# Score and value matmuls of the kept-token attention recast as 64 by 64 array tiles, with the value product issued key block by key block

A Trainium2 kernel in Tile, reviewed for correctness before it was run.

## The reference

~~~python
import numpy as np
import jax
import jax.numpy as jnp
def _softmax(x, axis=-1):
    return jax.nn.softmax(x, axis=axis)
def _gelu(x):
    return jax.nn.gelu(x, approximate=True)
def _silu(x):
    return jax.nn.silu(x)
def _sigmoid(x):
    return jax.nn.sigmoid(x)
def _layernorm(x, axis=-1, eps=1e-05):
    m = jnp.mean(x, axis=axis, keepdims=True)
    v = jnp.var(x, axis=axis, keepdims=True)
    return (x - m) / jnp.sqrt(v + eps)
def _scatter_add(tgt, idx, src, axis=0):
    return tgt.at[idx].add(src)
def _segment_sum(src, seg, n):
    return jax.ops.segment_sum(src, seg, n)
kernel_name = 'mk_cond_resid_d1_seqx_r2_c37050'
def setup_inputs(seed: int=0):
    np.random.seed(seed)
    _w = jnp.asarray
    def _rec_inputs():
        import jax
        import jax.numpy as jnp
        _rk = jax.random.key(seed)
        x = 7.22e-05 + 1 * jax.random.normal(jax.random.fold_in(_rk, 1), (8, 512, 1024), jnp.float32)
        _lenS = 512 - jax.random.randint(jax.random.fold_in(_rk, 7), (8,), 0, max(1, 512 // 4) + 1, jnp.int32)
        _lenS2 = 512 - jax.random.randint(jax.random.fold_in(_rk, 8), (8,), 0, max(1, 512 // 4) + 1, jnp.int32)
        cond_2048 = jax.random.bernoulli(jax.random.fold_in(_rk, 11), 0.5063, (8, 1024)).astype(jnp.float32)
        return (x, cond_2048)
    x, cond_2048 = _rec_inputs()
    def _L0_cond_setup():
        import jax, jax.numpy as jnp
        import numpy as np
        NH = 8
        NEG = -1e+30
        key = jax.random.key(seed)
        k1, k2, k3, k4 = jax.random.split(key, 4)
        B, D, T = (4, 512, 1024)
        x = jax.random.normal(k1, (B, D, T), dtype=jnp.float32)
        mask = jax.random.randint(k2, (B, T), 0, 2).astype(jnp.float32)
        lim = float(np.sqrt(6.0 / (D + D)))
        Wq = jax.random.uniform(k3, (D, D), dtype=jnp.float32, minval=-lim, maxval=lim)
        Wo = jax.random.uniform(k4, (D, D), dtype=jnp.float32, minval=-lim, maxval=lim)
        return {'x': x, 'mask': mask, 'Wq': Wq, 'Wo': Wo}
    _L0_cond_all = _L0_cond_setup()
    _L0_cond_in = {k: v for k, v in _L0_cond_all.items() if k in ('Wq', 'Wo')}
    del _L0_cond_all
    return {'x': x, 'cond_2048': cond_2048, 'L0_cond_Wq': _L0_cond_in['Wq'], 'L0_cond_Wo': _L0_cond_in['Wo']}
def reference(x, cond_2048, L0_cond_Wq, L0_cond_Wo):
    import jax
    import jax.numpy as jnp
    def _L0_cond_ref(x, mask, Wq, Wo):
        import jax, jax.numpy as jnp
        import numpy as np
        NH = 8
        NEG = -1e+30
        B, D, T = x.shape
        dk = D // NH
        scale = 1.0 / jnp.sqrt(jnp.asarray(dk, x.dtype))
        xt = jnp.transpose(x, (0, 2, 1))
        q = xt @ Wq.T
        qh = q.reshape(B, T, NH, dk).transpose(0, 2, 1, 3)
        scores = scale * jnp.einsum('bhqd,bhkd->bhqk', qh, qh)
        cmask = mask[:, None, None, :]
        rmask = mask[:, None, :, None]
        logits = (scores * cmask + (1.0 - cmask) * NEG) * rmask
        attn = jax.nn.softmax(logits, axis=-1)
        ctx = jnp.einsum('bhqk,bhkd->bhqd', attn, qh)
        ctx = ctx.transpose(0, 2, 1, 3).reshape(B, T, D)
        out = ctx @ Wo.T
        return jnp.transpose(out, (0, 2, 1))
    x = x + _L0_cond_ref(x, cond_2048, L0_cond_Wq, L0_cond_Wo)
    return x
_drawn_inputs = setup_inputs
def setup_inputs(seed=0):
    import zlib
    import numpy as np
    out = dict(_drawn_inputs(seed))
    spreads = {}
    factors = {}
    for name, (base, spread) in spreads.items():
        noise = np.random.default_rng([zlib.crc32(name.encode()), seed]).standard_normal(out[name].shape)
        drawn = base * np.exp(spread * noise) if base else spread * noise
        out[name] = jnp.asarray(drawn.astype(out[name].dtype))
    for name, factor in factors.items():
        out[name] = (out[name] * factor).astype(out[name].dtype)
    return out
~~~

## The kernel before

This version passed the check below.

Parts that the change does not touch are left out, as marked.

~~~python
import math
from collections import deque
from contextlib import ExitStack
import concourse.bass as bass
import concourse.tile as tile
from concourse import mybir
from concourse.masks import make_identity
from concourse._compat import with_exitstack
F32 = mybir.dt.float32
I32 = mybir.dt.int32
AF = mybir.ActivationFunctionType
ALU = mybir.AluOpType
AX = mybir.AxisListType
PSUM = bass.MemoryType.PSUM
DRAM = bass.MemoryType.DRAM
NH = 8
NEG = -1e30
BIG = 3.0e38
Q = 32
ENGINES = [getattr(mybir.EngineType, e) for e in ("PE", "Activation", "DVE", "Pool", "SP")]
SHORT = 544
LONG = 576
TINY = 1e-26
@with_exitstack
def attention_of_all_tokens(ctx, tc, x, mask, out, ident, wqT, woT):
    nc = tc.nc
    B, D, T = x.shape
    P = 128
    DK = D // NH
    SCALE = 1.0 / math.sqrt(DK)
    ND = D // P
    NT = T // P
    NB = 512
    NN = T // NB
    G = NB // P
    A = P // Q
    sb = ctx.enter_context(tc.tile_pool(name="gsb", bufs=2))
    ps = ctx.enter_context(tc.tile_pool(name="gps", bufs=2, space=PSUM))
    dr = ctx.enter_context(tc.tile_pool(name="gdr", bufs=2, space=DRAM))
    def bank(name):
        return ps.tile([P, NB], F32, tag="t", name=name, bufs=4)
    xs, cqs, ncs, npens = {}, {}, {}, {}
    def load_batch(b):
        xs[b] = []
        for c in range(ND):
            xt = sb.tile([P, T], F32, tag="x", name=f"x_{b}_{c}", bufs=ND)
            nc.sync.dma_start(xt, x[b, c * P : (c + 1) * P, :])
            xs[b].append(xt)
    def load_mask(b):
        cq = sb.tile([P, NT], F32, tag="cq", name=f"cq_{b}")
        with nc.allow_non_contiguous_dma(reason="a column of the mask"):
            nc.sync.dma_start(cq, mask[b].rearrange("(t p) -> p t", p=P))
        n = sb.tile([P, NB], F32, tag="nc", name=f"nc_{b}")
# ... lines 54 to 59 left out
        npen = sb.tile([P, T], F32, tag="npen", name=f"npen_{b}")
# ... lines 61 to 64 left out
    def prep_tasks(b, pr):
        nm = f"{b}_{pr}"
        qT = sb.tile([P, T], F32, tag="qT", name=f"qT_{nm}", bufs=1)
        def project(n):
# ... lines 69 to 81 left out
            for h in range(2):
                rows = slice(h * DK, (h + 1) * DK)
                q2 = sb.tile([P, T], F32, tag="q2", name=f"q2_{nm}_{h}", bufs=3)
# ... lines 85 to 87 left out
                k2 = sb.tile([P, NB], F32, tag="k2", name=f"k2_{nm}_{h}", bufs=3)
                nc.gpsimd.tensor_tensor(k2, q2[:, 0:NB], ncs[b], ALU.mult)
                q2s[b, pr, h], k2s[b, pr, h] = q2, k2
        def values():
            v = sb.tile([P, T], F32, tag="v", name=f"v_{nm}", bufs=1)
# ... lines 93 to 95 left out
            vds[b, pr] = dr.tile([P, T], F32, tag="vd", name=f"vd_{nm}", bufs=3)
# ... lines 97 to 99 left out
    def spread(b, pr, h):
        if (b, pr) not in vds:
            return
        v4 = sb.tile([P, DK, T // Q], F32, tag="v4", name=f"v4_{b}_{pr}_{h}", bufs=2)
# ... lines 104 to 110 left out
    def scores(u):
# ... lines 112 to 114 left out
        s = ps.tile([P, T], F32, tag="s", name=f"s_{nm}")
# ... lines 116 to 124 left out
        if c == 0:
            sums[b, pr, h] = sb.tile([P, NT], F32, tag="sum", name=f"sum_{nm}")
            rs[b, pr, h] = sb.tile([P, T // Q, NT, Q], F32, tag="r", name=f"r_{nm}")
        e = sb.tile([P, T], F32, tag="e", name=f"e_{nm}", bufs=3)
        least = sb.tile([P, 1], F32, tag="least", name=f"least_{nm}", bufs=4)
# ... lines 130 to 135 left out
        es[u] = e
    def turn(u):
        b, pr, h, c = u
        nc.vector.transpose(
            rs[b, pr, h][:, :, c, :], es.pop(u).rearrange("p (b j) -> p b j", j=Q)
        )
    def invert(head):
        ris[head] = sb.tile([P, NT], F32, tag="ri", name="ri_%d_%d_%d" % head)
        nc.vector.reciprocal(ris[head], sums.pop(head))
    def shares(head):
# ... lines 146 to 150 left out
        rt = sb.tile([NT, P], F32, tag="rt", name=f"rt_{nm}")
        nc.scalar.copy(rt, pt[:NT, :P])
        row = dr.tile([NT, P], F32, tag="row", name=f"row_{nm}")
        nc.sync.dma_start(row, rt)
        if h == 0:
            rbs[b, pr] = sb.tile([P, T], F32, tag="rb", name=f"rb_{nm}", bufs=1)
# ... lines 157 to 160 left out
    def attend(head, part):
# ... lines 162 to 181 left out
        if h == 0:
            tes[b, pr] = [
                sb.tile([P, NT, A, Q], F32, tag=f"te{m}", name=f"te{m}_{nm}", bufs=1)
                for m in range(2)
            ]
            cTs[b, pr] = [
                sb.tile([P, NB], F32, tag="cT", name=f"cT_{nm}_{n}", bufs=10) for n in range(NN)
# ... lines 189 to 208 left out
    def output(b, ec, n):
        nm = f"{b}_{ec}_{n}"
        cols = slice(n * NB, (n + 1) * NB)
        xr = sb.tile([P, NB], F32, tag="xr", name=f"xr_{nm}")
# ... lines 213 to 222 left out
        o = sb.tile([P, NB], F32, tag="o", name=f"o_{nm}")
# ... lines 224 to 271 left out
def attention_of_kept_tokens(ctx, tc, x, mask, wq, wo, out, ident, wqT, woT, verdict, flag):
    nc = tc.nc
    B, D, T = x.shape
    P = 128
    DK = D // NH
    SCALE = 1.0 / math.sqrt(DK)
    ND = D // P
    NT = T // P
    NB = 512
    NN = T // NB
    G = NB // P
    A = P // Q
    NQ = 4
    NC = -(-LONG // P)
    LAST = NC - 1
    LP = LAST * P
    W = NC * P
    assert LP < SHORT < LONG == LP + DK and DK == P // 2
    NK = KH = END = 0
    sizes, places = [], []
    def fit_to(n):
        nonlocal NK, KH, END
        NK, KH, END = n, n // 2, n - LP
# ... lines 295 to 297 left out
    sb = ctx.enter_context(tc.tile_pool(name="fsb", bufs=2))
    ps = ctx.enter_context(tc.tile_pool(name="fps", bufs=2, space=PSUM))
    dr = ctx.enter_context(tc.tile_pool(name="fdr", bufs=2, space=DRAM))
    keep = ctx.enter_context(tc.tile_pool(name="keep", bufs=1))
    count = keep.tile([P, LONG], F32, name="count")
    zero = keep.tile([1, D], F32, name="zero")
    quadrant = keep.tile([P, A], F32, name="quadrant")
    within = keep.tile([P, Q], F32, name="within")
    key = keep.tile([P, NC], F32, name="key")
    kept = keep.tile([P, B], F32, name="kept")
    origin = keep.tile([P, B, NT], I32, name="origin")
    placed = keep.tile([P, B, NT], F32, name="placed")
    block_origin = keep.tile([P, B, NT], I32, name="block_origin")
    pads = keep.tile([P, B, NC], F32, name="pads")
    pens = keep.tile([P, B, NC], F32, name="pens")
    low = keep.tile([P, 2, LAST], F32, name="low")
    lowest = keep.tile([P, DK], F32, name="lowest")
    sums = [keep.tile([P, 2, LAST], F32, name=f"sums_{i}") for i in range(2)]
    ends = [keep.tile([P, 2], F32, name=f"ends_{i}") for i in range(2)]
    rings = [keep.tile([P, W], F32, name=f"qT_{i}") for i in range(4)]
    lacks = keep.tile([P, B], F32, name="lacks")
    ris = [keep.tile([P, Q], F32, name=f"ris_{i}") for i in range(2)]
    homes = [keep.tile([B * NT, P], F32, name=f"home_{i}") for i in range(2)]
    seen = {}
    ranks = dr.tile([B * NT, P], F32, name="ranks", bufs=1)
    def bank(name):
        return ps.tile([P, NB], F32, tag="t", name=name, bufs=4)
# ... lines 325 to 327 left out
    def load_piece(b, i, queue=None):
# ... lines 329 to 331 left out
        if d == 0:
            xs[b].append(sb.tile([P, ND, NB], F32, tag="x", name=f"x_{b}_{r}", bufs=NN))
# ... lines 334 to 340 left out
    def queries_of(b):
        parts[b] = sb.tile([P, KH], F32, tag="part", name=f"part_{b}")
# ... lines 343 to 351 left out
    def turn_first(i):
# ... lines 353 to 356 left out
        if i == 0:
            xds[0] = dr.tile([T + 1, D], F32, tag="xd_0", name="xd_0", bufs=1)
            nc.sync.dma_start(xds[0][T : T + 1, :], zero)
        tag = "oc" if i < NC else "xin"
        xt = sb.tile([P, D], F32, tag=tag, name=f"xt_0_{i}", bufs=NC)
# ... lines 362 to 366 left out
    def mean_first():
        xbars[0] = keep.tile([P, ND, NN], F32, name="xbar_0")
        for r in range(NN):
            nc.vector.tensor_reduce(xbars[0][:, :, r], xs[0][r], axis=AX.X, op=ALU.add)
    def turn(b, i):
        n = T // NQ
        r, at = divmod(i * n, NB)
        if i == 0:
            xds[b] = dr.tile([T + 1, D], F32, tag="xd", name=f"xd_{b}")
            nc.sync.dma_start(xds[b][T : T + 1, :], zero)
        xt = sb.tile([P, n // Q, P], F32, tag="xt", name=f"xt_{b}_{i}", bufs=2)
# ... lines 378 to 388 left out
    def add_features(b, i):
        r, d = divmod(i, ND)
        if i == 0:
            xbars[b] = sb.tile([P, ND, NN], F32, tag="xbar", name=f"xbar_{b}")
        junk = sb.tile([P, NB], F32, tag="junka", name=f"junka_{b}_{i}", bufs=1)
        nc.scalar.activation(junk, xs[b][r][:, d, :], AF.Copy, accum_out=xbars[b][:, d, r : r + 1])
    def mean_of(b):
        total = sb.tile([P, ND], F32, tag="total", name=f"total_{b}")
        nc.vector.tensor_tensor(total, xbars[b][:, :, 0], xbars[b][:, :, 1], ALU.add)
        xmeans[b] = sb.tile([P, ND, A], F32, tag="mean", name=f"mean_{b}")
# ... lines 399 to 404 left out
    def place_ranks(b):
        rank = sb.tile([P, T], F32, tag="rank", name=f"rank_{b}", bufs=1)
        found = sb.tile([P, NC], F32, tag="found", name=f"found_{b}")
        if b:
            source = sb.tile([P, NC], I32, tag="source", name=f"source_{b}")
        else:
            source = keep.tile([P, NC], I32, name="source_0")
# ... lines 412 to 418 left out
    def search(b, i):
        rank, found, source = searches[b]
        junk = sb.tile([P, T], F32, tag="junk", name=f"junk_{b}_{i}", bufs=1)
# ... lines 422 to 429 left out
    def gather(b, i):
# ... lines 431 to 433 left out
        xin = sb.tile([P, D], F32, tag="xin", name=f"xin_{b}_{i}", bufs=NC)
# ... lines 435 to 441 left out
    def collect(b, i):
# ... lines 443 to 445 left out
        for d in range(ND):
            nc.tensor.transpose(
                pt[:, d * n : (d + 1) * n], xin[:n, d * P : (d + 1) * P], ident[:n, :n]
            )
        m = min(n, NK - 1 - i * P)
        nc.scalar.copy(
            xcs[b][:, :, i * P : i * P + m],
            pt[:, : ND * n].rearrange("p (d n) -> p d n", d=ND)[:, :, :m],
        )
    def put_mean(b):
        xcs[b] = sb.tile([P, ND, NK], F32, tag="xc", name=f"xc_{b}", bufs=1)
        pm = bank(f"mean_{b}")
        for d in range(ND):
            nc.tensor.matmul(
                pm[d * Q : (d + 1) * Q, :A], within, xmeans[b][:, d, :], start=True, stop=True
            )
        nc.scalar.mul(xcs[b][:, :, NK - 1], pm[:, :A], 1.0 / T)
    qTs, vs, tops, biases = {}, {}, {}, {}
    def project(pair, hf):
        b, pr = pair
        nm = f"{b}_{pr}"
        if hf == 0:
            qTs[pair] = rings[pr % 4]
        qT = qTs[pair]
        cols = slice(hf * KH, (hf + 1) * KH)
        pq = bank(f"pq_{nm}_{hf}")
        for d in range(ND):
            nc.tensor.matmul(
                pq[:, :KH],
                wqT[:, d, pr * P : (pr + 1) * P],
                xcs[b][:, d, cols],
                start=(d == 0),
                stop=(d == ND - 1),
            )
        n = KH - hf
        nc.scalar.copy(qT[:, hf * KH : hf * KH + n], pq[:, :n])
        if hf == 1:
            nc.scalar.copy(
                qT[:, NK:W].rearrange("p (r k) -> p r k", k=END),
                pq[:, KH - END : KH].unsqueeze(1).to_broadcast([P, (W - NK) // END, END]),
            )
    turned = {}
    def turn_values(pair):
        nm = "%d_%d" % pair
        qT = qTs[pair]
        turned[pair] = []
        for at, n in ((0, LAST), (LAST, 1)):
            pt = bank(f"v_{nm}_{at}")
            for i in range(n):
                c = at + i
                nc.tensor.transpose(
                    pt[:, i * P : (i + 1) * P], qT[:, c * P : (c + 1) * P], ident
                )
            turned[pair].append((at, n, pt))
    def copy_values(pair):
        v = sb.tile([P, NC, P], F32, tag="v", name="v_%d_%d" % pair, bufs=4)
        for at, n, pt in turned.pop(pair):
            nc.scalar.copy(
                v[:, at : at + n, :], pt[:, : n * P].rearrange("p (c d) -> p c d", d=P)
            )
        vs[pair] = v
    def values(pair):
        turn_values(pair)
        copy_values(pair)
    def lengths_of(pair):
        nm = "%d_%d" % pair
        sq = sb.tile([P, NC, P], F32, tag="sq", name=f"sq_{nm}", bufs=1)
        nc.scalar.activation(sq, vs[pair], AF.Square)
        lengths = sb.tile([P, 2 * NC], F32, tag="len", name=f"len_{nm}")
        nc.vector.tensor_reduce(
# ... lines 516 to 520 left out
        tops[pair] = sb.tile([P, 1], F32, tag="top", name=f"top_{nm}")
        nc.vector.tensor_reduce(tops[pair], lengths, axis=AX.X, op=ALU.max)
    def bias_of(pair):
        b, pr = pair
        pt = bank(f"top_{b}_{pr}")
        nc.tensor.transpose(pt[:, :P], tops.pop(pair).to_broadcast([P, P]), ident)
        m = sb.tile([P, 1], F32, tag="m", name=f"m_{b}_{pr}")
        nc.vector.tensor_reduce(m, pt[:, :P], axis=AX.X, op=ALU.max)
        nc.vector.tensor_scalar(m, m, -SCALE, None, ALU.mult)
        biases[pair] = sb.tile([P, NC], F32, tag="bias", name=f"bias_{b}_{pr}")
        nc.vector.tensor_scalar(biases[pair], pens[:, b, :], m, None, ALU.add)
    es, rbs, cTs, shares = {}, {}, {}, {}
    def scores(pair, c):
        qT, nm = qTs[pair], "%d_%d_%d" % (*pair, c)
        heads = [slice(h * DK, (h + 1) * DK) for h in range(2)]
        keys = slice(c * P, c * P + (P if c < LAST else DK))
        queries = [slice(hf * KH, (hf + 1) * KH) for hf in range(2)]
        bias = biases[pair][:, c : c + 1]
        if c < LAST:
            e = sb.tile([P, 2, 2, KH], F32, tag="e", name=f"e_{nm}", bufs=6)
            ss = [ps.tile([P, 2, NB], F32, tag="s", name=f"s_{nm}_{h}") for h in range(2)]
            for hf in range(2):
                for h in range(2):
                    nc.tensor.matmul(
                        ss[h][:, hf, :KH],
                        qT[heads[h], keys],
                        qT[heads[h], queries[hf]],
                        start=True,
                        stop=True,
                    )
            for h in range(2):
                nc.scalar.activation(
                    e[:, :, h, :],
                    ss[h][:, :, :KH],
                    AF.Exp,
                    bias=bias,
                    scale=SCALE,
                    accum_out=sums[pair[1] % 2][:, h, c : c + 1],
                )
        else:
            e = sb.tile([P, 1, 2, KH], F32, tag="el", name=f"el_{nm}")
            s = ps.tile([P, 2, NB], F32, tag="s", name=f"s_{nm}")
            for hf in range(2):
                to = slice(hf * DK, (hf + 1) * DK)
                for h in range(2):
                    nc.tensor.matmul(
                        s[to, h, :KH], qT[heads[h], keys], qT[heads[h], queries[hf]], start=True, stop=True
                    )
            nc.scalar.activation(e[:, 0, :, :], s[:, :, :KH], AF.Exp, bias=bias, scale=SCALE)
            share = sb.tile([P, LAST], F32, tag="share", name=f"share_{nm}")
            nc.scalar.activation(share, biases[pair][:, :LAST], AF.Exp)
            shares[pair] = share
        es[pair, c] = e
    def add_ends(pair):
        b, pr = pair
        e = es[pair, LAST]
        for h in range(2):
            junk = sb.tile([P, T], F32, tag="junk", name=f"junk_{b}_{pr}_{h}", bufs=1)
            nc.vector.tensor_tensor_reduce(
                junk[:, :KH], e[:, 0, h, :], parts[b], 1.0, 0.0, ALU.mult, ALU.add, ends[pr % 2][:, h : h + 1]
            )
    def weigh(pair, av, c, hf, first, last):
        v, e = vs[pair], es[pair, c]
        for h in range(2):
            head = slice(h * DK, (h + 1) * DK)
            keys = slice(0, P) if c < LAST else slice(hf * DK, (hf + 1) * DK)
            nc.tensor.matmul(
                av[head, :KH],
                v[keys, c, head],
                e[keys, hf if c < LAST else 0, h, :],
                start=(c == first),
                stop=(c == last),
            )
    avs = {}
    def attend_short(pair):
        nm = "%d_%d" % pair
        avs[pair] = [bank(f"av_{nm}_{hf}") for hf in range(2)]
        cTs[pair] = sb.tile([P, NK], F32, tag="cT", name=f"cT_{nm}", bufs=ND + 3)
        for hf in range(2):
            weigh(pair, avs[pair][hf], LAST, hf, LAST, LAST - 1)
    def attend_half(pair, hf):
        av = avs[pair][hf]
        for c in range(LAST):
            weigh(pair, av, c, hf, LAST, LAST - 1)
        nc.scalar.copy(cTs[pair][:, hf * KH : (hf + 1) * KH], av[:, :KH])
    def attend_last(pair):
        nm = "%d_%d" % pair
        inv = inverses(pair)
        cTs[pair] = sb.tile([P, NK], F32, tag="cT", name=f"cT_{nm}", bufs=ND + 3)
        for hf in range(2):
            cols = slice(hf * KH, (hf + 1) * KH)
            av = bank(f"av_{nm}_{hf}")
            for c in range(NC):
                weigh(pair, av, c, hf, 0, LAST)
                if hf == 0 and c == 1:
                    spread(pair, inv)
                    sum_last(pair)
            nc.vector.tensor_tensor(cTs[pair][:, cols], av[:, :KH], rbs[pair][:, cols], ALU.mult)
        nc.vector.tensor_copy(cTs[pair][:, NK - 1 : NK], qTs.pop(pair)[:, W - 1 : W])
    def spread(pair, inv):
        rb = rbs[pair] = sb.tile([P, W], F32, tag="rb", name="rb_%d_%d" % pair)
        for at, n in ((0, LAST), (LAST, 1)):
            pt = bank("rb_%d_%d" % (pair[1], at))
            for i in range(n):
                for h in range(2):
                    nc.tensor.matmul(
                        pt[h * DK : (h + 1) * DK, i * P : (i + 1) * P],
                        inv[:, h, at + i : at + i + 1].to_broadcast([P, DK]),
                        ident,
                        start=True,
                        stop=True,
                    )
            nc.scalar.copy(rb[:, at * P : (at + n) * P], pt[:, : n * P])
    def inverses(pair):
        b, pr = pair
        acc, ri = sums[pr % 2], ris[pr % 2]
        full = shares.pop(pair)
        nc.vector.scalar_tensor_tensor(
            full, full, lacks[:, b : b + 1], pads[:, b, :LAST], ALU.mult, ALU.add
        )
        nc.vector.tensor_tensor(acc, acc, full.unsqueeze(1).to_broadcast([P, 2, LAST]), ALU.add)
        nc.vector.tensor_tensor(low, low, acc, ALU.min)
        nc.vector.tensor_scalar(acc, acc, TINY, None, ALU.max)
        inv = ri[:, : 2 * NC].rearrange("p (h c) -> p h c", h=2)
        nc.vector.reciprocal(inv[:, :, :LAST], acc)
        nc.vector.tensor_scalar(inv[:, :, LAST], ends[pr % 2], pads[:, b, LAST:NC], None, ALU.add)
        return inv
    def invert(pair):
# ... lines 649 to 651 left out
        rt = sb.tile([P, Q], F32, tag="rt", name=f"rt_{b}_{pr}")
        nc.vector.transpose(rt, ri)
        row = dr.tile([2, NC, A, Q], F32, tag="row", name=f"row_{b}_{pr}")
# ... lines 655 to 658 left out
        rb = sb.tile([P, W], F32, tag="rb", name=f"rb_{b}_{pr}")
# ... lines 660 to 672 left out
    def contexts(pair):
        sum_last(pair)
        cT, rb = cTs[pair], rbs.pop(pair)
        nc.vector.tensor_tensor(cT, cT, rb[:, :NK], ALU.mult)
        nc.vector.tensor_copy(cT[:, NK - 1 : NK], qTs.pop(pair)[:, W - 1 : W])
    ods, gs, xrs = {}, {}, {}
    copies, rests = [], deque()
    def output(b, i, wait=False):
        n = sizes[i]
        if i == 0:
            ods[b] = dr.tile([NK, D], F32, tag="od", name=f"od_{b}")
# ... lines 684 to 686 left out
        for pr in range(ND):
            for k in range(parts):
                nc.tensor.matmul(
                    po[k * n : (k + 1) * n, :w],
                    cTs[b, pr][:, i * P : i * P + n],
                    woT[:, pr, k * w : (k + 1) * w],
                    start=(pr == 0),
                    stop=(pr == ND - 1),
                )
        def copy():
            oc = sb.tile([P, D], F32, tag="oc", name=f"oc_{b}_{i}", bufs=NC)
            nc.scalar.copy(oc[:, :w], po[:, :w])
            for k in range(parts):
                nc.gpsimd.dma_start(
                    ods[b][places[i], k * w : (k + 1) * w], oc[k * n : (k + 1) * n, :w]
                )
        if wait:
            copies.append(copy)
        else:
            copy()
    partials = {}
    def begin_output(b, i):
        n = sizes[i]
        po = bank(f"pa_{b}_{i}")
        for pr in range(ND - 1):
            nc.tensor.matmul(
                po[:n, :],
                cTs[b, pr][:, i * P : i * P + n],
                woT[:, pr, :],
                start=(pr == 0),
                stop=(pr == ND - 2),
            )
        pa = sb.tile([P, D], F32, tag="xin", name=f"pa_{b}_{i}", bufs=NC)
        nc.scalar.copy(pa[:n, :], po[:n, :])
        partials[i] = pa
    def end_output(b, i):
        n = sizes[i]
        if i == 0:
            ods[b] = dr.tile([NK, D], F32, tag="od", name=f"od_{b}")
        po = bank(f"po_{b}_{i}")
        nc.tensor.matmul(
            po[:n, :],
            cTs[b, ND - 1][:, i * P : i * P + n],
            woT[:, ND - 1, :],
            start=True,
            stop=True,
        )
        oc = sb.tile([P, D], F32, tag="oc", name=f"oc_{b}_{i}", bufs=NC)
# ... lines 735 to 745 left out
    def load_rest(b, a):
        if a == 0:
            xrs[b] = sb.tile([P, D // Q, T // A], F32, tag="xr", name=f"xr_{b}", bufs=1)
        nc.sync.dma_start(xrs[b][a * Q : (a + 1) * Q, :, :], in_blocks(x[b])[a])
    def finish_blocks(b, i):
        o = sb.tile([P, D // Q, Q], F32, tag="o", name=f"o_{b}_{i}", bufs=2)
# ... lines 752 to 756 left out
        if (i + 1) % n == 0:
            cols = slice((i + 1 - n) * Q, (i + 1) * Q)
            def store(a):
                nc.sync.dma_start(
                    in_blocks(out[b])[a][:, :, cols], xr[a * Q : (a + 1) * Q, :, cols]
                )
            for a in range(A):
                if n == NT:
                    rests.append(lambda a=a: store(a))
                else:
                    stores[0].append(lambda a=a: store(a))
    def fetch_last(b):
        for i in range(NT):
            tag, bufs = ("xin", NC) if i < NC else ("g", NT)
            g = sb.tile([P, D], F32, tag=tag, name=f"g_{b}_{i}", bufs=bufs)
# ... lines 772 to 779 left out
    def keep_step(pair, c):
        step = sb.tile([1, 1], F32, tag="step", name="step_%d_%d_%d" % (*pair, c))
        nc.gpsimd.tensor_copy(step, es[pair, c][0:1, 0, 0, 0:1])
    def fetch(b, i):
        g = sb.tile([P, D], F32, tag="g", name=f"g_{b}_{i}", bufs=NT)
# ... lines 785 to 791 left out
    def finish_tokens(b, i):
# ... lines 793 to 795 left out
        for d in range(ND):
            nc.tensor.transpose(pt[:, d * P : (d + 1) * P], gs[b, i][:, d::ND], ident)
        nc.vector.tensor_tensor(xr, pt.rearrange("p (d t) -> p d t", d=ND), xr, ALU.add)
        nc.scalar.dma_start(
# ... lines 800 to 806 left out
    pairs = [(b, pr) for b in range(B) for pr in range(ND)]
    def slots_of(p):
        b, pr = pairs[p]
        todo = [[] for _ in range(NC)]
        before = pairs[p - 1] if 0 < p < len(pairs) - 1 else None
        behind = pairs[p + 1] if p + 1 < len(pairs) else None
        ahead = pairs[p + 2] if p + 2 < len(pairs) else None
        if before:
            todo[0].append(lambda: attend_short(before))
            for hf in range(2):
                todo[1 + hf].append(lambda hf=hf: attend_half(before, hf))
        if p == 0:
            todo[0].append(lambda: project(behind, 1))
            todo[1].append(lambda: values(behind))
        if behind:
            if p == 0:
                todo[2].append(lambda: lengths_of(behind))
            elif p != ND - 1:
                todo[1].insert(0, lambda: lengths_of(behind))
        late = p == 2
        if pr == 2 and b + 1 < B:
            at = (2, 2, 2, 3, 3) if late else (1, 2, 2, 2, 2)
            todo[at[0]].append(lambda: put_mean(b + 1))
            for i in range(NC):
                todo[at[i]].append(lambda i=i: collect(b + 1, i))
        if p == ND - 1:
            todo[3].append(lambda: values(behind))
            todo[3].append(lambda: lengths_of(behind))
        if ahead:
            for hf in range(2):
                todo[4 if late else 3].append(lambda hf=hf: project(ahead, hf))
        if ahead and not late:
            todo[4].append(lambda: turn_values(ahead))
            if 0 < b < B - 1 and pr > 0 or b + 1 == B and pr == 1:
                todo[4].append(lambda: copy_values(ahead))
        if p == ND - 1:
            for d in range(ND):
                todo[3 + d // 2].append(lambda d=d: turn_weights(woT, "wo", d))
        if pr == 1 and b + 1 == B:
            for i in range(NC):
                todo[(3, 3, 4, 4, 4)[i]].append(lambda i=i: output(b - 1, i))
        elif pr > 0 and 0 < b < B - 1:
            if pr == 1:
                todo[3].append(lambda: output(b - 1, 0))
            for i in {1: (1, LAST), 2: (2,), 3: (3,)}[pr]:
                todo[4].append(lambda i=i: output(b - 1, i, True))
        if p + 1 == len(pairs):
            for i in range(NC):
                todo[(1, 1, 2, 3, 4)[i]].append(lambda i=i: begin_output(b, i))
        return todo
    def load_weights(w, nm, queue=None):
        ws = []
        for e in range(ND):
            t = sb.tile([P, D], F32, tag="g", name=f"{nm}_{e}", bufs=NT)
            (queue or nc.sync).dma_start(t, w[e * P : (e + 1) * P, :])
            ws.append(t)
        return ws
    def order_columns(w, nm):
        ws = []
        for e in range(ND):
            t = sb.tile([P, D], F32, tag="g", name=f"{nm}_in_order_{e}", bufs=NT)
            nc.scalar.copy(
                t.rearrange("p (a d f) -> p a d f", a=A, d=ND),
                w[e].rearrange("p (a f d) -> p a d f", a=A, d=ND),
            )
            ws.append(t)
        return ws
    def turn_weights(wT, nm, d):
        pt = bank(f"{nm}_t{d}")
        for e in range(ND):
            nc.tensor.transpose(
                pt[:, e * P : (e + 1) * P], weights[nm][e][:, d * P : (d + 1) * P], ident
            )
        nc.scalar.copy(wT[:, d, :], pt)
    def early():
        BC = B * NT
        mrow = keep.tile([BC, P], F32, name="mrow")
# ... lines 884 to 887 left out
        ones = keep.tile([P, P], F32, name="ones")
        nc.gpsimd.memset(ones, 1.0)
        upto = keep.tile([P, P], F32, name="upto")
        before = keep.tile([BC, B, NT], F32, name="before")
        same = keep.tile([BC, B], F32, name="same")
# ... lines 893 to 898 left out
        where(same, same, [[NT, B]], ALU.is_ge, NT - 1, -1)
        nc.gpsimd.tensor_copy(before, same.unsqueeze(2).to_broadcast([BC, B, NT]))
        where(before, before, [[NT, B], [1, NT]], ALU.is_gt, 0, -1)
        nc.gpsimd.iota(
            key, pattern=[[P, NC]], base=0, channel_multiplier=1, allow_small_or_imprecise_dtypes=True
        )
        nc.gpsimd.iota(
# ... lines 906 to 908 left out
            channel_multiplier=0,
            allow_small_or_imprecise_dtypes=True,
        )
        for ri in ris:
# ... lines 913 to 919 left out
        totals = keep.tile([BC, 2], F32, name="totals")
        spread = keep.tile([BC, 2, P], F32, name="spread")
        odd = keep.tile([BC, P], F32, name="odd")
# ... lines 923 to 929 left out
        mcol = keep.tile([P, BC], F32, name="mcol")
# ... lines 931 to 939 left out
        rank = keep.tile([BC, P], F32, name="rank_row")
# ... lines 941 to 962 left out
        most = keep.tile([P, 2], F32, name="most")
# ... lines 964 to 977 left out
    def place_all():
        BC = B * NT
# ... lines 980 to 986 left out
    def turn_places():
        BC = B * NT
# ... lines 989 to 992 left out
    def late(n):
# ... lines 994 to 1016 left out
        TURN = [(3, 1), (3, 3), (0, 0), (0, 2)]
        LOAD = {(1, 3): (0, 1), (1, 4): (2, 3), (2, 0): (4,), (2, 1): (5,), (2, 2): (6,), (2, 3): (7,)}
        TURN_LATER = [(0, 2), (0, 4), (1, 0), (1, 1)]
        FEATURES = {(r, k): (r * G + k - 1, *((r * G + 3,) if k == 3 else ())) for r in range(NN) for k in (1, 2, 3)}
        SEARCH = {(2, 1): (0,), (2, 2): (1,), (2, 3): (2,), (2, 4): (3,), (3, 0): (4,)}
        LATER = {(1, 1): (0,), (1, 2): (1,), (1, 3): (2, 3), (1, 4): (4,)}
        GATHER = {(1, 3): (0, 1), (1, 4): (2, 3, 4)}
        GATHER_LATER = {(1, 4): (0, 1, 2), (2, 0): (3,), (2, 1): (4,)}
        FETCH = {
# ... lines 1026 to 1034 left out
        FINISH = {
# ... lines 1036 to 1043 left out
        FETCH_SOON = {**FETCH, (1, 3): (6,), (1, 4): (7,), (2, 0): (), (2, 1): ()}
        FINISH_SOON = {**FINISH, (1, 4): (6, 7), (2, 2): (), (2, 3): ()}
        FETCH_LAST = {(2, k): (k,) for k in range(NC)} | {(3, k): (NC + k,) for k in range(NT - NC)}
        FINISH_LAST = {(3, 3): (0, 1), (3, 4): (2, 3, 4)}
        REST = {(3, 2): (0,), (3, 3): (1,), (3, 4): (2,)}
        REST_LAST = {(2, 3): (0,), (2, 4): (1,), (3, 0): (2,), (3, 1): (3,)}
        for p, pair in enumerate(pairs):
            b, pr = pair
            before = pairs[p - 1] if p else None
            todo = slots_of(p)
            for k, c in enumerate(order):
                scores(pair, c)
                if k == (4 if p == ND - 1 else 3) and p + 1 < len(pairs):
                    bias_of(pairs[p + 1])
                if k == 0 and p + 1 < len(pairs) and pairs[p + 1] in turned:
                    copy_values(pairs[p + 1])
                if k == 0:
                    for copy in copies:
                        copy()
                    copies.clear()
                if k == 1:
                    add_ends(pair)
                if k == 0 and before:
                    if p + 1 < len(pairs):
                        invert(before)
                    else:
                        inv = inverses(before)
                if p + 1 == len(pairs):
                    if k == 1:
                        spread(before, inv)
                        contexts(before)
                elif k == 4 and before:
                    contexts(before)
                if b + 1 < B:
                    at = TURN if b else TURN_LATER
                    if pr < 2 and (pr, k) in at:
                        turn(b + 1, at.index((pr, k)))
                    for i in FEATURES.get((pr, k), ()):
                        add_features(b + 1, i)
                    if pr == 1 and k == 4:
                        mean_of(b + 1)
                    for i in () if b else LATER.get((pr, k), ()):
                        search(b + 1, i)
                    if pr == 0 and k == 1:
                        queries_of(b + 1)
                    for i in (GATHER if b else GATHER_LATER).get((pr, k), ()):
                        keep_step(pair, c)
                        gather(b + 1, i)
                if b + 2 < B:
                    if pr == 3 and (pr, k) in TURN:
                        turn(b + 2, TURN.index((pr, k)))
                    for i in LOAD.get((pr, k), ()):
                        load_piece(b + 2, i)
                    if pr == 1 and k == 4:
                        load_ranks(b + 2)
                    for i in SEARCH.get((pr, k), ()):
                        search(b + 2, i)
                if b > 1 and (pr, k) == (0, 0):
                    load_rest(b - 2, A - 1)
                if b > 0:
# ... lines 1104 to 1109 left out
                if b + 1 == B:
                    for i in FETCH_LAST.get((pr, k), ()):
                        keep_step(pair, c)
                        fetch(b - 1, i)
                if p == 0 and k == 1:
                    place_all()
                if p == 1 and k == 4:
                    turn_places()
                if p == ND - 1 and k < 2:
                    place_blocks(k)
                if b > 1:
                    for i in (FINISH if b + 1 < B else FINISH_SOON).get((pr, k), ()):
                        finish_blocks(b - 2, i)
                if b + 1 == B:
                    for i in FINISH_LAST.get((pr, k), ()):
                        finish_blocks(b - 1, i)
                for task in todo[k]:
                    task()
                issue_stores()
                if rests:
                    rests.popleft()()
            if p + 2 == len(pairs):
                attend_short(pair)
                for hf in range(2):
                    attend_half(pair, hf)
        tc.mark_branch_hint_location("again", "LikelyTaken", engines=ENGINES)
        last = pairs[-1]
        attend_last(last)
        for i in (0, LAST, *range(1, LAST)):
            end_output(B - 1, i)
        for i in range(5, NT):
            finish_blocks(B - 2, i)
        issue_stores()
        worst = sb.tile([P, 2], F32, tag="worst", name="worst")
# ... lines 1144 to 1148 left out
        pt = bank("worst_t")
        nc.tensor.transpose(pt[:1, :P], worst[:, 0:1], ident)
        one = sb.tile([1, 1], F32, tag="one", name="one")
        nc.vector.tensor_reduce(one, pt[:1, :P], axis=AX.X, op=ALU.min)
# ... lines 1153 to 1160 left out
def turn_all_weights(ctx, tc, weights, ident):
    nc = tc.nc
    P, ND, D = weights[0][1].shape
    sb = ctx.enter_context(tc.tile_pool(name="wsb", bufs=2 * ND))
    ps = ctx.enter_context(tc.tile_pool(name="wps", bufs=2, space=PSUM))
    for k, (w, wT) in enumerate(weights):
        rows = []
        for e in range(ND):
            t = sb.tile([P, D], F32, tag="w", name=f"w_{k}_{e}")
            nc.sync.dma_start(t, w[e * P : (e + 1) * P, :])
            rows.append(t)
        for d in range(ND):
            pt = ps.tile([P, D], F32, tag="wt", name=f"wt_{k}_{d}")
            for e in range(ND):
                nc.tensor.transpose(
                    pt[:, e * P : (e + 1) * P], rows[e][:, d * P : (d + 1) * P], ident
                )
            nc.scalar.copy(wT[:, d, :], pt)
@with_exitstack
def kernel_body(
# ... lines 1181 to 1187 left out
):
    nc = tc.nc
    B, D, T = x.shape
    P = 128
    ND = D // P
    const = ctx.enter_context(tc.tile_pool(name="const", bufs=1))
    ident = const.tile([P, P], F32, name="ident")
    wqT = const.tile([P, ND, D], F32, name="wqT")
    woT = const.tile([P, ND, D], F32, name="woT")
    verdict = const.tile([P, 1], I32, name="verdict")
    flag = const.tile([1, 1], I32, name="flag")
# ... lines 1199 to 1216 left out
_INS = ['x', 'cond_2048', 'L0_cond_Wq', 'L0_cond_Wo']
_OUTS = [((8, 512, 1024), 'float32')]
def kernel(**inputs):
# ... lines 1220 to 1223 left out
    from concourse.bass_utils import run_bass_kernel_spmd as _run
    nc = _bacc.Bacc("TRN2", target_bir_lowering=False, num_devices=1)
    arrays, args = {}, []
    for name in _INS:
        a = _np.ascontiguousarray(inputs[name])
        arrays[f"in_{name}_dram"] = a
        args.append(nc.dram_tensor(f"in_{name}_dram", a.shape, _mybir.dt.from_np(a.dtype), kind="ExternalInput").ap())
    for i, (shape, dtype) in enumerate(_OUTS):
        dt = _mybir.dt.from_np(_np.dtype(dtype))
        args.append(nc.dram_tensor(f"out_{i}_dram", shape, dt, kind="ExternalOutput").ap())
# ... lines 1234 to 1239 left out
~~~

## The change

The change aims to keep all four 64 by 64 tiles of the PE array busy. Each full key block's score product is split into two 64-key halves, so two heads and two halves give four tiles. The value product runs one key block at a time and contracts 64 keys per matmul. It alternates which row half feeds which of the two accumulator banks, so the two row halves always work on different banks.

~~~diff
--- before.py
+++ after.py
@@ -540,15 +540,16 @@
             e = sb.tile([P, 2, 2, KH], F32, tag="e", name=f"e_{nm}", bufs=6)
             ss = [ps.tile([P, 2, NB], F32, tag="s", name=f"s_{nm}_{h}") for h in range(2)]
             for hf in range(2):
                 for h in range(2):
-                    nc.tensor.matmul(
-                        ss[h][:, hf, :KH],
-                        qT[heads[h], keys],
-                        qT[heads[h], queries[hf]],
-                        start=True,
-                        stop=True,
-                    )
+                    for r in range(2):
+                        nc.tensor.matmul(
+                            ss[h][r * DK : (r + 1) * DK, hf, :KH],
+                            qT[heads[h], c * P + r * DK : c * P + (r + 1) * DK],
+                            qT[heads[h], queries[hf]],
+                            start=True,
+                            stop=True,
+                        )
             for h in range(2):
                 nc.scalar.activation(
                     e[:, :, h, :],
                     ss[h][:, :, :KH],
@@ -597,13 +598,26 @@
         avs[pair] = [bank(f"av_{nm}_{hf}") for hf in range(2)]
         cTs[pair] = sb.tile([P, NK], F32, tag="cT", name=f"cT_{nm}", bufs=ND + 3)
         for hf in range(2):
             weigh(pair, avs[pair][hf], LAST, hf, LAST, LAST - 1)
-    def attend_half(pair, hf):
-        av = avs[pair][hf]
-        for c in range(LAST):
-            weigh(pair, av, c, hf, LAST, LAST - 1)
-        nc.scalar.copy(cTs[pair][:, hf * KH : (hf + 1) * KH], av[:, :KH])
+    def attend(pair, c):
+        v, e = vs[pair], es[pair, c]
+        for turn in range(2):
+            for r in (turn, 1 - turn):
+                hf = r ^ turn
+                keys = slice(r * DK, (r + 1) * DK)
+                for h in range(2):
+                    head = slice(h * DK, (h + 1) * DK)
+                    nc.tensor.matmul(
+                        avs[pair][hf][head, :KH],
+                        v[keys, c, head],
+                        e[keys, hf, h, :],
+                        start=False,
+                        stop=(c == LAST - 1 and turn == 1),
+                    )
+        if c == LAST - 1:
+            for hf in range(2):
+                nc.scalar.copy(cTs[pair][:, hf * KH : (hf + 1) * KH], avs[pair][hf][:, :KH])
     def attend_last(pair):
         nm = "%d_%d" % pair
         inv = inverses(pair)
         cTs[pair] = sb.tile([P, NK], F32, tag="cT", name=f"cT_{nm}", bufs=ND + 3)
@@ -812,10 +826,10 @@
         behind = pairs[p + 1] if p + 1 < len(pairs) else None
         ahead = pairs[p + 2] if p + 2 < len(pairs) else None
         if before:
             todo[0].append(lambda: attend_short(before))
-            for hf in range(2):
-                todo[1 + hf].append(lambda hf=hf: attend_half(before, hf))
+            for c in range(LAST):
+                todo[1 + c // 2].append(lambda c=c: attend(before, c))
         if p == 0:
             todo[0].append(lambda: project(behind, 1))
             todo[1].append(lambda: values(behind))
         if behind:
@@ -1129,10 +1143,10 @@
                 if rests:
                     rests.popleft()()
             if p + 2 == len(pairs):
                 attend_short(pair)
-                for hf in range(2):
-                    attend_half(pair, hf)
+                for c in range(LAST):
+                    attend(pair, c)
         tc.mark_branch_hint_location("again", "LikelyTaken", engines=ENGINES)
         last = pairs[-1]
         attend_last(last)
         for i in (0, LAST, *range(1, LAST)):
~~~

## The check

The check is the build for the chip, then a run in the instruction-level simulator with its race detector on. The run must end, and the outputs must be finite and agree with the reference within bounds. The ways it can end:

A. it passes
B. a data race: two accesses to the same memory (SBUF, PSUM or DRAM) that nothing orders, a PSUM bank conflict among them
C. a semaphore race: a wait that different increments can meet, or an increment or clear that is not ordered with a wait and can change what the wait sees
D. deadlock or hang: instructions wait on each other for ever, whether the build finds the cycle, the simulator stops, or the run times out
E. NaN or inf turns up in an output or on the way
F. wrong values: finite, but they differ from the reference by more than the check allows
G. a read of memory that was never written or still holds another tile's data, or an access out of bounds
H. the build refuses the kernel: no space, an operand or instruction that the hardware rules do not allow, or a check of the builder such as low-precision accumulation
I. the chip stops the program with an error

## The review, before the run

**Row tiles sharing an accumulator bank (least trusted).** In `attend`, both row halves now add into the same `avs[pair][hf]`. By the Trainium skill's PSUM page, writes from different row tiles into one bank and quadrant at the same time are a collision.

`for r in (turn, 1 - turn)` with `hf = r ^ turn` gives this order per block, each entry covering h=0 and h=1: (r0, bank 0), (r1, bank 1), (r1, bank 0), (r0, bank 1).
- The first r1 write to bank 0 reuses array tile (r1, h), so it waits for the (r1, bank 1) matmul. That matmul started after (r0, bank 0) and has the same length `KH`.
- The (r0, bank 1) matmul starts after (r1, bank 0) has started, which is after (r1, bank 1) left its tile.
- The next block opens with (r0, bank 0) behind (r0, bank 1) on the same row tile.
- `attend_short` ends with r1 on bank 1, and block 0 opens with r0 on bank 0.

No neighbouring pair puts different row tiles on one bank. The skill's tensor-engine page also has matmuls starting and ending in program order.

**Coverage.** turn 0 gives (r, hf) = (0,0), (1,1); turn 1 gives (1,0), (0,1). Each half of the keys meets each half of the queries once, for both heads. `v[keys, c, head]` and `e[keys, hf, h, :]` start on the same partition and match the old `weigh` indices for c < LAST.

**Written bits.** `attend_short` still calls `weigh` with first = LAST, so `start=True` opens each head's two quadrants of each bank over columns 0:KH. Every later matmul has `start=False` and adds. `stop` is set at c = 3 on turn 1, the last write of each (hf, h).

**Scores.** `ss[h][r * DK : (r + 1) * DK, hf, :KH]` takes 64 key columns from `c * P + r * DK`, so row r*64+i holds key c*128+r*64+i as before. Each `start=True` clears only its own two quadrants of bank hf. Row tile h writes only `ss[h]`, so within a block no bank sees two row tiles. The Exp reads all four pieces through the same tile, so Tile orders it. The short block already used K=64, M=64 with outputs at partitions 0 and 64, so operand legality is proven.

**PSUM slots.** Tag "t" has 4 banks and "s" has 2 tiles of 2 banks, 8 in all. Bank 0 of `avs` is now held until the end of slot 2 instead of slot 1.
- In slot 1 after `attend`, only `put_mean` and `collect` can follow, one bank each with immediate evacuation.
- Two-bank holders are `values` and `turn_values`. At p = 0 there is no `before`; otherwise they run in slots 3 or 4.
- `copy_values` and the deferred `copies` run at k = 0, ahead of `attend_short`.

At most 2 + 2 banks are live, and no evacuation waits on a later `attend`.

**SBUF slots.** Tag "e" has 6 buffers and each pair uses 4. Blocks 0 and 1 are now released in slot 1 and blocks 2 and 3 in slot 2. The old code released all four in slot 2, so pressure falls. `cT` has 7 buffers, is first written in slot 2, and is next used by `contexts` at k = 4.

**Python and schedule.** LAST = 4, so `1 + c // 2` gives slots 1, 1, 2, 2. `c=c` is bound in the lambda. The local `turn` shadows the helper only inside `attend`. Both visible callers of `attend_half` are replaced. The tail at p + 2 == len(pairs) runs `attend_short` and then all four blocks before p = 31 reads `cTs`.

**Reads and numerics.** Blocks below LAST cover columns 0 to 511, all written in `qT`, `v` and `e`. Only the fp32 summation grouping changes. The ACT copy of one bank does not touch the other bank.

Chances: A 0.84, B 0.06, C 0.01, D 0.03, E 0.01, F 0.02, G 0.01, H 0.01, I 0.01.

Forecast: A

## The result

The version failed with a data race.

~~~text
PsumBankConflict: PSUM bank conflict (core 0): PE WRITE(av_0_0_0_8128) and the earlier PE WRITE(av_0_0_0_8128) both use PSUM bank 3, partitions 0-31, and nothing orders them: the earlier instruction is PE instruction #179 and engine PE is only synchronized with PE instructions through #166. PSUM collision: two Tensor Engine matmuls from different row tiles (stationary operands at SBUF partitions 0 and 64, tiling mode 64x64) write the same PSUM bank quadrant (partitions 0-63 and 0-63) without ordering. The PE array runs different row tiles of one tiling mode concurrently; on trn2 this is NRT error 1004 (PSUM_COLLISION) at 4 or more fp32 columns per matmul and silently wrong sums at 1-2 columns. Order the two with a semaphore wait, or put them on different banks. (neuron-cc's scheduler fences such pairs, in a pass concourse does not run; Tile serializes the accesses to each PSUM bank.)
Prior Instruction I-8169 :  PE Matmult out=[dt.float32@av_0_0_0_8128_set:[[512, 64], [1, 272]]] in=[dt.float32@e_0_0_0_7968_set:[[1088, 64], [1, 272]], dt.float32@v_0_0_7930_set:[[640, 64], [1, 64]]] start_tensor_calc=False stop_tensor_calc=False tile_size=(64, 64) tile_position=(0, 0)  update:S[PE_49]++1
Current Instruction I-8173 :  PE Matmult out=[dt.float32@av_0_0_0_8128_set:[[512, 64], [1, 272]]] in=[dt.float32@e_0_0_0_7968_set+69632:[[1088, 64], [1, 272]], dt.float32@v_0_0_7930_set+40960:[[640, 64], [1, 64]]] start_tensor_calc=False stop_tensor_calc=False tile_size=(64, 64) tile_position=(64, 0) 
~~~

## Why

**The fault.** In `attend`, both key halves add into the same accumulator bank. The line `for r in (turn, 1 - turn):` with `hf = r ^ turn` gives this order for each block:
- turn 0: r=0 into bank 0, then r=1 into bank 1;
- turn 1: r=1 into bank 0, then r=0 into bank 1.

Each entry is two matmuls, h=0 and h=1. The half `r` picks `keys = slice(r * DK, (r + 1) * DK)`, so the operands start at partition 0 or 64. That start decides the row tile of the PE array. The output `avs[pair][hf][head, :KH]` depends only on `hf` and `h`, so two row tiles write the same bank and the same partitions.

**The message, decoded.** `e_0_0_0` and `v_0_0` name pair (0, 0), block 0, and 272 columns make `KH` 272.
- The prior instruction I-8169 has `tile_position=(0, 0)` and no operand offset, so r=0, hf=0, h=0.
- The current instruction I-8173 has `tile_position=(64, 0)`. Its `e` offset is 69632 = 64 × 1088 and its `v` offset is 40960 = 64 × 640. Both are partition 64 of the same column ranges, so r=1, hf=0, h=0.

In code order the first of these is matmul 1 of `attend(before, 0)` and the second is matmul 5. The instruction numbers also differ by 4.

In code order this is the first change of row tile on an accumulator of this pair. `attend_short` puts r=0 on bank 0 and r=1 on bank 1, and turn 0 of block 0 keeps that pairing.

**Why nothing orders them.** The earlier write is PE instruction #179, and PE is synchronized with itself only through #166. The tool does not count issue order on one engine as an order between different row tiles of one tiling mode, because it takes such tiles to run at the same time. The printed lines hold no wait between the two matmuls.

The message says Tile serializes the accesses to each bank. Here no ordering reached this pair, and the evidence does not show why.

The crossing is not a single slip. Each (hf, h) accumulator changes row tile once inside each of the four blocks and once between blocks. That is 4 + 3 = 7 times, or 28 per pair.

**Repair.** None is shown. A small one that the code supports, not run, keeps the block-by-block issue but contracts all 128 keys at once. The matmul loops of `attend` become:

`for hf in range(2): weigh(pair, avs[pair][hf], c, hf, LAST, LAST - 1)`

For c < LAST, `weigh` uses `slice(0, P)`, so no two 64-row tiles share a bank over these blocks. These are the matmuls that passed in the version before, only with the two banks interleaved by block. This takes the crossing of row tiles out of these blocks, but it gives up the four-tile packing of the value product.

A separate bank for each (r, hf) would keep the packing, but it needs four banks. Two query halves cannot share a bank, since 2 × 272 = 544 exceeds 512 columns. Tag `"t"` has only four slots, and other work uses them too.

**Unrelated lines.** The split in `scores` ties row tile h to its own `ss[h]`, so it does not make this conflict. The slot change `1 + c // 2` and the two copies at the end of `attend` have no part in it.

**Not settled.** The run stopped at the first report, so the numbers and the rest of the run are unproven.

## On a chip

The Trainium skill's PSUM page says that TensorE writes from different row tiles of one tiling mode into one bank and quadrant collide on trn2: error 1004 at four or more fp32 columns, and here there are 272. It leaves the ordering to software, so the code has no guarantee on a chip. Whether these alternating matmuls would really overlap in time there is not shown.

## The review in hindsight

The review put the right place first and quoted the right rule, then closed it wrongly and gave B only 0.06. The step that failed is "The first r1 write to bank 0 reuses array tile (r1, h), so it waits for the (r1, bank 1) matmul. That matmul started after (r0, bank 0) and has the same length `KH`." This is a timing estimate, and it was taken as an order that the race detector would accept.

"No neighbouring pair puts different row tiles on one bank" looked only at adjacent groups. The reported pair is four matmuls apart.

The review also leaned on matmuls starting and ending in program order. That says the earlier one ends first, not that it ends before the later one starts.

Its own list already held the answer: (r0, bank 0) and (r1, bank 0), with no semaphore wait named between them. In code order only three PE matmuls of the same loops stand between the two, and no work of another engine. The question left unasked was which semaphore orders the two.

## What to carry to other kernels

When a matmul is split into row tiles, list for each PSUM bank and quadrant every operand start partition that writes it. If two different row tiles of one tiling mode appear, look for a wait that covers the completion of the earlier matmul, or an explicit drain, before the later one, or give them different banks. Issue order on the tensor engine, and estimates of when a tile becomes free, did not count as that order here. Splitting the contraction of one accumulator over row tiles always raises this question.
